# A change to a kernel

A Trainium2 kernel in raw Bass. Each change is traced through the code before it is run; then its result is given, and at the end why.

## The inputs

From the reference program:

~~~python
kernel_name = 'mk_conv_seq_d1_conv_nchw256_f40d03'
_drawn_inputs = setup_inputs
def setup_inputs(seed: int = 0):
    np.random.seed(seed)
    _w = jnp.asarray
    def _rec_inputs():
        import jax
        import jax.numpy as jnp
        _gk = jax.random.key(seed)
        x = 7.22e-05 + 1 * jax.random.normal(jax.random.fold_in(_gk, 1), (16, 256, 64, 32), jnp.float32)
        return x
    x = _rec_inputs()
    def _L0_conv_setup():
        import jax, jax.numpy as jnp
        import numpy as np
        B, C, H, W = (16, 256, 64, 32)
        HID = C // 8
        NEG = -9000000000000000.0
        def _spatial_adj(h, w):
            ii, jj = np.meshgrid(np.arange(h), np.arange(w), indexing='ij')
            pi, pj = (ii.reshape(-1), jj.reshape(-1))
            di = np.abs(pi[:, None] - pi[None, :])
            dj = np.abs(pj[:, None] - pj[None, :])
            return (di <= 1) & (dj <= 1) & ~((di == 0) & (dj == 0))
        def _channel_adj(c):
            i = np.arange(c)
            return np.abs(i[:, None] - i[None, :]) == 1
        def _bn_relu(y, g, b, m, v):
            inv = g / jnp.sqrt(v + 1e-05)
            return jax.nn.relu(y * inv[:, None, None] + (b - m * inv)[:, None, None])
        key = jax.random.key(seed)
        ks = jax.random.split(key, 12)
        return {'x': jax.random.normal(ks[0], (B, C, H, W), dtype=jnp.float32), 'wa': jax.random.normal(ks[1], (HID, C), dtype=jnp.float32) * 0.05, 'ga': jax.random.uniform(ks[2], (HID,), dtype=jnp.float32) + 0.5, 'ba': jax.random.normal(ks[3], (HID,), dtype=jnp.float32) * 0.1, 'ma': jnp.zeros((HID,), dtype=jnp.float32), 'va': jnp.ones((HID,), dtype=jnp.float32), 'ws': jax.random.normal(ks[4], (HID, C), dtype=jnp.float32) * 0.05, 'gs': jax.random.uniform(ks[5], (HID,), dtype=jnp.float32) + 0.5, 'bs': jax.random.normal(ks[6], (HID,), dtype=jnp.float32) * 0.1, 'ms': jnp.zeros((HID,), dtype=jnp.float32), 'vs': jnp.ones((HID,), dtype=jnp.float32), 'gama': jax.random.uniform(ks[7], (1,), dtype=jnp.float32)}
    _L0_conv_all = _L0_conv_setup()
    _L0_conv_in = {k: v for k, v in _L0_conv_all.items() if k in ('wa', 'ga', 'ba', 'ma', 'va', 'ws', 'gs', 'bs', 'ms', 'vs', 'gama', )}
    del _L0_conv_all
    return {
        "x": x,
        "L0_conv_wa": _L0_conv_in["wa"],
        "L0_conv_ga": _L0_conv_in["ga"],
        "L0_conv_ba": _L0_conv_in["ba"],
        "L0_conv_ma": _L0_conv_in["ma"],
        "L0_conv_va": _L0_conv_in["va"],
        "L0_conv_ws": _L0_conv_in["ws"],
        "L0_conv_gs": _L0_conv_in["gs"],
        "L0_conv_bs": _L0_conv_in["bs"],
        "L0_conv_ms": _L0_conv_in["ms"],
        "L0_conv_vs": _L0_conv_in["vs"],
        "L0_conv_gama": _L0_conv_in["gama"],
    }
def setup_inputs(seed=0):
    import zlib
    import numpy as np
    out = dict(_drawn_inputs(seed))
    spreads = {'L0_conv_ma': (0.0, 0.1),
     'L0_conv_va': (1.0, 0.6),
     'L0_conv_ms': (0.0, 0.3),
     'L0_conv_vs': (1.0, 0.594)}
    factors = {}
    for name, (base, spread) in spreads.items():
        noise = np.random.default_rng([zlib.crc32(name.encode()), seed]).standard_normal(out[name].shape)
        drawn = base * np.exp(spread * noise) if base else spread * noise
        out[name] = jnp.asarray(drawn.astype(out[name].dtype))
    for name, factor in factors.items():
        out[name] = (out[name] * factor).astype(out[name].dtype)
    return out
~~~

## The kernel

This version passes the check below.

~~~python
from contextlib import ExitStack
import concourse.bass as bass
from concourse import mybir
B, C, H, W = 16, 256, 64, 32
HID = C // 8
P = 128
HALF = C // P
N = H * W
QUARTERS = P // HID
QR = H // QUARTERS
QN = QR * W
WIN = 4 * W
KEYS = WIN // 2
GROUPS = N // WIN
GQ = GROUPS // QUARTERS
STEPS = B * QUARTERS
XBUFS = 3
KEYBUFS = 3
BLENDS = 4
NEG = -9000000000000000.0
TOP = 3.0e38
BLOCK = 64
BAND = BLOCK + 1
SHIFT = 96
SIDES, PAIRS, POWERS = 100, 104, 108
EVEN, ODD = 5 * KEYS, 4 * KEYS
HALVES = N // 2
C_ID, C_DOWN = 0, P
C_BAND = 2 * P
C_END = C_BAND + 3 * BAND
C_MASK = C_END + 4
C_ALL = C_MASK + 3 * WIN
TAIL = STEPS - 2
V_GAMA = 8
def graph_attention(nc, x, x_t, x_near, w_t, vectors, constants, out):
    fp32, bf16 = mybir.dt.float32, mybir.dt.bfloat16
    ALU = mybir.AluOpType
    ACT = mybir.ActivationFunctionType
    AX = mybir.AxisListType
    x_img = x.rearrange("b (p h) r w -> b p h (r w)", h=HALF)
    out_img = out.rearrange("b (p h) r w -> b p h (r w)", h=HALF)
    ctx = ExitStack()
    with ctx:
        def sb(name, shape, dt=fp32):
            return ctx.enter_context(nc.sbuf_tensor(name, shape, dt))
        def bank(name):
            return ctx.enter_context(nc.psum_tensor(name, [P, 512], fp32))
        def sem(name):
            return ctx.enter_context(nc.semaphore(name))
        xs = [sb(f"x{j}", [P, HALF, N + 4 * W]) for j in range(XBUFS)]
        near = [sb(f"near{j}", [P, QUARTERS, HALF, QN]) for j in range(2)]
        upper = [sb(f"upper{j}", [P, GROUPS + 1, C]) for j in range(KEYBUFS)]
        const = sb("const", [P, C_ALL])
        zeros_b = sb("zeros_b", [P, QN], bf16)
        wt = sb("wt", [P, HALF, 2 * HID])
        vec = sb("vec", [P, 9])
        bn = sb("bn", [P, 8, 2])
        mix = sb("mix", [P, 2])
        warm = sb("warm", [P, 1])
        query = [sb(f"query{j}", [P, QN]) for j in range(2)]
        key = [sb(f"key{j}", [P, 3 * KEYS + 2 * EVEN]) for j in range(2)]
        neg_max = [sb(f"neg_max{i}", [P, GQ]) for i in range(2)]
        row_sum = [sb(f"row_sum{i}", [P, GQ]) for i in range(2)]
        row_inv = [sb(f"row_inv{i}", [P, GQ]) for i in range(2)]
        probs = [sb(f"probs{i}", [P, GQ, WIN]) for i in range(2)]
        probs_t = [sb(f"probs_t{i}", [P, GQ * P]) for i in range(2)]
        band = sb("band", [P, 3, BAND])
        gram = sb("gram", [P, 1])
        pair_max = sb("pair_max", [P, 2])
        gram_d = sb("gram_d", [P, 2, 2])
        pair_sum = sb("pair_sum", [P, 2])
        pair_inv = sb("pair_inv", [P, 2])
        catt = sb("catt", [P, 2, 2])
        elu = [sb(f"elu{i}", [P, HALF, QN]) for i in range(2)]
        blend = [sb(f"blend{i}", [P, HALF, QN]) for i in range(BLENDS)]
        tr = bank("tr")
        score = [bank(f"score{i}") for i in range(2)]
        gb = bank("gb")
        pairs = gb[:, PAIRS:PAIRS + 4].rearrange("p (s l) -> p s l", l=2)
        powers = gb[:, POWERS:POWERS + 4].rearrange("p (s l) -> p s l", l=2)
        z = [[bank(f"z{i}{h}") for h in range(HALF)] for i in range(2)]
        def projections(b):
            return (gb, gb, gb) if b else (z[0][0], z[0][1], z[1][0])
        vec_in = sem("vec_in")
        wt_in = sem("wt_in")
        masks_in = sem("masks_in")
        ident_in = sem("ident_in")
        x_in = [[sem(f"x_in{j}{i}") for i in range(2)] for j in range(XBUFS)]
        near_in = [[sem(f"near_in{j}{q}") for q in range(QUARTERS)] for j in range(2)]
        upper_in = [[sem(f"upper_in{j}{i}") for i in range(2)] for j in range(KEYBUFS)]
        stored = [sem(f"stored{i}") for i in range(BLENDS)]
        pads_done = sem("pads_done")
        zeros_done = sem("zeros_done")
        bn_step = sem("bn_step")
        bn_var = sem("bn_var")
        bn_root = sem("bn_root")
        bn_done = sem("bn_done")
        z_open = sem("z_open")
        query_done = sem("query_done")
        query_out = sem("query_out")
        odd_done = sem("odd_done")
        odd_out = sem("odd_out")
        even_done = sem("even_done")
        even_out = sem("even_out")
        score_done = sem("score_done")
        max_done = sem("max_done")
        exp_done = sem("exp_done")
        inv_done = sem("inv_done")
        norm_done = sem("norm_done")
        pt_done = sem("pt_done")
        pt_out = sem("pt_out")
        gram_done = sem("gram_done")
        gram_step = sem("gram_step")
        gram_side = sem("gram_side")
        shift_done = sem("shift_done")
        gram_ready = sem("gram_ready")
        gram_exp = sem("gram_exp")
        catt_done = sem("catt_done")
        product_done = sem("product_done")
        mix_done = sem("mix_done")
        z_half = sem("z_half")
        z_done = sem("z_done")
        ez_done = sem("ez_done")
        elu_done = sem("elu_done")
        gama_done = sem("gama_done")
        keep_done = sem("keep_done")
        blend_done = sem("blend_done")
        tail_done = sem("tail_done")
        block = ctx.enter_context(nc.Block())
        ident = const[:, C_ID:C_ID + P]
        def real(s):
            return 0 <= s < STEPS
        def cols(q):
            return slice(W + q * QN, W + (q + 1) * QN)
        @block.sync
        def _(sp):
            def load_x(b, i):
                if b >= XBUFS:
                    s = (b - XBUFS) * QUARTERS + 2 * i + 1
                    sp.wait_ge(even_done, b - XBUFS + 1)
                    sp.wait_ge(product_done, 2 * s + 2)
                    sp.wait_ge(keep_done, s + 1)
                sp.dma_start(xs[b % XBUFS][:, :, W + i * HALVES:W + (i + 1) * HALVES],
                             x_img[b][:, :, i * HALVES:(i + 1) * HALVES]).then_inc(x_in[b % XBUFS][i], 16)
            def load_near(b, q):
                if b >= 2:
                    sp.wait_ge(mix_done, 2 * ((b - 2) * QUARTERS + q) + 2)
                sp.dma_start(near[b % 2][:, q, :, :], x_near[b, q]).then_inc(near_in[b % 2][q], 16)
            def load_by_key(b, i):
                if b >= KEYBUFS:
                    sp.wait_ge(z_done, (b - KEYBUFS) * QUARTERS + 2 * i + 2)
                part = slice(i * GROUPS // 2, (i + 1) * GROUPS // 2 + i)
                sp.dma_start(upper[b % KEYBUFS][:, part, :], x_t[b][:, part, :]).then_inc(upper_in[b % KEYBUFS][i], 16)
            def store(s):
                b, q = s // QUARTERS, s % QUARTERS
                if s < TAIL:
                    sp.wait_ge(blend_done, s + 1)
                    sp.dma_start(out_img[b, :, :, q * QN:(q + 1) * QN], blend[s % BLENDS][:, :, :])\
                        .then_inc(stored[s % BLENDS], 16)
                else:
                    for h in range(HALF):
                        sp.wait_ge(tail_done, 2 * (s - TAIL) + h + 1)
                        sp.dma_start(out_img[b, :, h, q * QN:(q + 1) * QN], blend[s % BLENDS][:, h, :])\
                            .then_inc(stored[s % BLENDS], 16)
            sp.dma_start(const[:, 0:C_BAND], constants[:, 0:C_BAND]).then_inc(ident_in, 16)
            load_x(0, 0)
            load_x(0, 1)
            load_by_key(0, 0)
            load_by_key(0, 1)
            sp.dma_start(const[:, C_BAND:], constants[:, C_BAND:]).then_inc(masks_in, 16)
            sp.wait_ge(odd_done, 1)
            load_near(0, 0)
            load_x(1, 0)
            load_x(1, 1)
            sp.wait_ge(score_done, 2)
            for q in range(1, QUARTERS):
                load_near(0, q)
            load_by_key(1, 0)
            for t in range(STEPS + 2):
                b, q = t // QUARTERS, t % QUARTERS
                if real(t):
                    sp.wait_ge(score_done, t - t % 2 + 2)
                    if t > 0:
                        sp.wait_ge(pt_done, t)
                if t == 1:
                    load_by_key(1, 1)
                if q % 2 == 1 and b + 2 < B:
                    load_by_key(b + 2, q // 2)
                if q % 2 == 0 and b + 2 < B:
                    load_x(b + 2, q // 2)
                if t > 0 and real(t):
                    sp.wait_ge(z_half, t)
                if b + 1 < B:
                    load_near(b + 1, q)
                if real(t - 2):
                    store(t - 2)
            for i in range(BLENDS):
                sp.wait_ge(stored[i], 16 * (STEPS // BLENDS + (i >= TAIL % BLENDS)))
        @block.gpsimd
        def _(pool):
            def keep_x(s):
                b, q = s // QUARTERS, s % QUARTERS
                if s == 0:
                    pool.wait_ge(bn_var, 1)
                pool.wait_ge(x_in[b % XBUFS][q // 2], 16 * (b // XBUFS + 1))
                if s >= BLENDS:
                    pool.wait_ge(stored[s % BLENDS], 16 * (s // BLENDS))
                nc.gpsimd.tensor_scalar(blend[s % BLENDS][:, :, :], xs[b % XBUFS][:, :, cols(q)], mix[:, 0:1],
                                        0.0 if s < TAIL else mix[:, 1:2],
                                        ALU.mult, ALU.add).then_inc(keep_done, 1)
            def add_elu(s):
                pool.wait_ge(elu_done, 2 * s + 2)
                nc.gpsimd.tensor_scalar(elu[s % 2][:, :, :], elu[s % 2][:, :, :], vec[:, V_GAMA:V_GAMA + 1], mix[:, 1:2],
                                        ALU.mult, ALU.add).then_inc(gama_done, 1)
                pool.wait_ge(keep_done, s + 1)
                pool.wait_ge(gama_done, s + 1)
                nc.gpsimd.tensor_tensor(blend[s % BLENDS][:, :, :], elu[s % 2][:, :, :], blend[s % BLENDS][:, :, :],
                                        ALU.add).then_inc(blend_done, 1)
            for j in range(XBUFS):
                nc.gpsimd.memset(xs[j][:, :, 0:W], 0.0).then_inc(pads_done, 1)
                nc.gpsimd.memset(xs[j][:, :, W + N:N + 2 * W], 0.0).then_inc(pads_done, 1)
            pool.wait_ge(bn_done, 1)
            for t in range(STEPS + 2):
                if real(t - 1):
                    keep_x(t - 1)
                if 0 <= t - 2 < TAIL:
                    add_elu(t - 2)
        @block.scalar
        def _(act):
            def move_query(b):
                act.wait_ge(query_done, b + 1)
                nc.scalar.activation(query[b % 2][:, :], projections(b)[0][:, :], ACT.Relu, bias=bn[:, 7, 0:1],
                                     scale=bn[:, 6, 0:1]).then_inc(query_out, 1)
            def move_odd(b):
                act.wait_ge(odd_done, b + 1)
                nc.scalar.activation(key[b % 2][:, EVEN:EVEN + ODD], projections(b)[1][:, 0:ODD], ACT.Relu,
                                     bias=bn[:, 7, 1:2], scale=bn[:, 6, 1:2]).then_inc(odd_out, 1)
            def move_even(b):
                act.wait_ge(even_done, b + 1)
                nc.scalar.activation(key[b % 2][:, 0:EVEN], projections(b)[2][:, 0:EVEN], ACT.Relu,
                                     bias=bn[:, 7, 1:2], scale=bn[:, 6, 1:2]).then_inc(even_out, 1)
            def exp_scores(s):
                act.wait_ge(max_done, s + 1)
                for v in range(GQ):
                    at = score[s % 2][:, v * WIN:(v + 1) * WIN]
                    last = nc.scalar.activation(at, at, ACT.Exp, bias=neg_max[s % 2][:, v:v + 1], scale=-1.0, accum_out=row_sum[s % 2][:, v:v + 1])
                last.then_inc(exp_done, 1)
            def exp_gram(b):
                act.wait_ge(gram_ready, b + 1)
                nc.scalar.activation(powers, gram_d[:, :, :], ACT.Exp).then_inc(gram_exp, 1)
            def move_probs(s):
                act.wait_ge(pt_done, s + 1)
                if s >= 2:
                    act.wait_ge(z_done, s - 1)
                nc.scalar.activation(probs_t[s % 2][:, :], tr[:, :], ACT.Copy).then_inc(pt_out, 1)
            def weigh_own(s, h):
                b, q = s // QUARTERS, s % QUARTERS
                act.wait_ge(catt_done, b + 1)
                if s < 2:
                    act.wait_ge(z_open, 1)
                if s >= 2:
                    act.wait_ge(elu_done, 2 * (s - 2) + h + 1)
                nc.scalar.activation(z[s % 2][h][:, :], xs[b % XBUFS][:, 1 - h, cols(q)], ACT.Identity,
                                     scale=catt[:, h, 1 - h:2 - h], bias=1.0).then_inc(product_done, 1)
            def exp_z(s, h):
                act.wait_ge(z_done, s + 1)
                if s >= 2:
                    act.wait_ge(blend_done, s - 1)
                nc.scalar.activation(elu[s % 2][:, h, :], z[s % 2][h][:, :], ACT.Exp, bias=-1.0)\
                    .then_inc(ez_done, 1)
            act.dma_start(vec[:, :], vectors).then_inc(vec_in, 16)
            act.dma_start(wt[:, :, :], w_t).then_inc(wt_in, 16)
            act.wait_ge(bn_var, 1)
            nc.scalar.activation(bn[:, 1, :], bn[:, 0, :], ACT.Sqrt).then_inc(bn_root, 1)
            nc.scalar.activation(warm[:, :], bn[:, 0, 0:1], ACT.Exp)
            act.wait_ge(bn_done, 1)
            move_query(0)
            move_odd(0)
            move_even(0)
            for t in range(STEPS + 2):
                b, q = t // QUARTERS, t % QUARTERS
                ahead = b + 1 < B
                if q == 1 and ahead:
                    move_odd(b + 1)
                if q == 3 and ahead:
                    move_even(b + 1)
                if q == 2 and real(t - 1):
                    move_probs(t - 1)
                for h in range(HALF):
                    if real(t - 2):
                        exp_z(t - 2, h)
                if q != 2 and real(t - 1):
                    move_probs(t - 1)
                if q == 0 and b < B:
                    exp_gram(b)
                if real(t):
                    exp_scores(t)
                for h in range(HALF):
                    if real(t):
                        weigh_own(t, h)
                if q == 1 and ahead:
                    move_query(b + 1)
        @block.vector
        def _(dve):
            steps = [0]
            def chain(ins):
                steps[0] += 1
                ins.then_inc(bn_step, 1)
                dve.wait_ge(bn_step, steps[0])
            gram_steps = [0]
            def then(ins):
                gram_steps[0] += 1
                ins.then_inc(gram_step, 1)
                dve.wait_ge(gram_step, gram_steps[0])
            def maxima(s):
                dve.wait_ge(score_done, s + 1)
                q = s % QUARTERS
                for v in range(GQ):
                    kind = 0 if q == 0 and v == 0 else 2 if q == QUARTERS - 1 and v == GQ - 1 else 1
                    mask = const[:, C_MASK + kind * WIN:C_MASK + (kind + 1) * WIN]
                    at = score[s % 2][:, v * WIN:(v + 1) * WIN]
                    last = nc.vector.tensor_tensor_reduce(at, at, mask, -1.0, TOP, ALU.add, ALU.min, neg_max[s % 2][:, v:v + 1])
                last.then_inc(max_done, 1)
            def normalise(s):
                dve.wait_ge(exp_done, s + 1)
                nc.vector.reciprocal(row_inv[s % 2][:, :], row_sum[s % 2][:, :]).then_inc(inv_done, 1)
                dve.wait_ge(inv_done, s + 1)
                if s >= 2:
                    dve.wait_ge(pt_done, s - 1)
                nc.vector.tensor_tensor(probs[s % 2][:, :, :], score[s % 2][:, :].rearrange("p (v m) -> p v m", m=WIN),
                                        row_inv[s % 2][:, :].unsqueeze(2).to_broadcast([P, GQ, WIN]),
                                        ALU.mult).then_inc(norm_done, 1)
            def mix_channels(s, h):
                b, q = s // QUARTERS, s % QUARTERS
                dve.wait_ge(near_in[b % 2][q], 16 * (b // 2 + 1))
                dve.wait_ge(product_done, 2 * s + h + 1)
                zh = z[s % 2][h]
                nc.vector.scalar_tensor_tensor(zh[:, :], near[b % 2][:, q, h, :], catt[:, h, h:h + 1],
                                               zh[:, :], ALU.mult, ALU.add).then_inc(mix_done, 1)
            def elu_out(s, h):
                dve.wait_ge(ez_done, 2 * s + h + 1)
                to = elu[s % 2][:, h, :] if s < TAIL else z[s % 2][h][:, :]
                nc.vector.scalar_tensor_tensor(to, elu[s % 2][:, h, :], 1.0, z[s % 2][h][:, :],
                                               ALU.min, ALU.max).then_inc(elu_done, 1)
            def add_tail(s, h):
                dve.wait_ge(elu_done, 2 * s + h + 1)
                dve.wait_ge(keep_done, s + 1)
                nc.vector.scalar_tensor_tensor(blend[s % BLENDS][:, h, :], z[s % 2][h][:, :], vec[:, V_GAMA:V_GAMA + 1],
                                               blend[s % BLENDS][:, h, :], ALU.mult, ALU.add).then_inc(tail_done, 1)
            def gram_pick(b):
                dve.wait_ge(gram_done, b + 1)
                then(nc.vector.tensor_tensor(band[:, :, :], const[:, C_BAND:C_BAND + 3 * BAND]
                                             .rearrange("p (l k) -> p l k", l=3),
                                             gb[:, 0:BAND].unsqueeze(1).to_broadcast([P, 3, BAND]),
                                             ALU.mult))
                then(nc.vector.reduce_sum(gb[:, SIDES:SIDES + 3], band[:, :, :], AX.X))
                nc.vector.tensor_copy(gram[:, :], gb[:, SIDES:SIDES + 1]).then_inc(gram_side, 1)
            def gram_softmax_in(b):
                dve.wait_ge(shift_done, b + 1)
                nc.vector.tensor_tensor(gb[:, PAIRS:PAIRS + 3], gb[:, SIDES:SIDES + 3], const[:, C_END:C_END + 3], ALU.add)
                then(nc.vector.tensor_tensor(gb[:, PAIRS + 3:PAIRS + 4], gb[:, SHIFT:SHIFT + 1],
                                             const[:, C_END + 3:C_END + 4], ALU.add))
                then(nc.vector.reduce_max(pair_max[:, :], pairs, AX.X))
                nc.vector.tensor_tensor(gram_d[:, :, :], pairs,
                                        pair_max[:, :].unsqueeze(2).to_broadcast([P, 2, 2]),
                                        ALU.subtract).then_inc(gram_ready, 1)
            def gram_softmax_out(b):
                dve.wait_ge(gram_exp, b + 1)
                then(nc.vector.reduce_sum(pair_sum[:, :], powers, AX.X))
                then(nc.vector.reciprocal(pair_inv[:, :], pair_sum[:, :]))
                nc.vector.tensor_tensor(catt[:, :, :], powers,
                                        pair_inv[:, :].unsqueeze(2).to_broadcast([P, 2, 2]),
                                        ALU.mult).then_inc(catt_done, 1)
            nc.vector.memset(zeros_b[:, :], 0.0).then_inc(zeros_done, 1)
            dve.wait_ge(vec_in, 16)
            part = vec[:, 0:8].rearrange("p (s n) -> p n s", s=2)
            chain(nc.vector.tensor_scalar(bn[:, 0, :], part[:, 3, :], 1e-5, None, ALU.add))
            nc.vector.tensor_scalar(mix[:, 0:1], vec[:, 8:9], -1.0, 1.0, ALU.mult, ALU.add)
            nc.vector.tensor_scalar(mix[:, 1:2], vec[:, 8:9], -1.0, None, ALU.mult).then_inc(bn_var, 1)
            dve.wait_ge(bn_root, 1)
            chain(nc.vector.reciprocal(bn[:, 2, :], bn[:, 1, :]))
            chain(nc.vector.tensor_tensor(bn[:, 3, :], bn[:, 0, :], bn[:, 2, :], ALU.mult))
            chain(nc.vector.tensor_tensor(bn[:, 4, :], bn[:, 1, :], bn[:, 3, :], ALU.add))
            chain(nc.vector.tensor_scalar(bn[:, 3, :], bn[:, 4, :], 0.5, None, ALU.mult))
            chain(nc.vector.reciprocal(bn[:, 5, :], bn[:, 3, :]))
            chain(nc.vector.tensor_tensor(bn[:, 6, :], part[:, 0, :], bn[:, 5, :], ALU.mult))
            chain(nc.vector.tensor_tensor(bn[:, 2, :], part[:, 2, :], bn[:, 6, :], ALU.mult))
            nc.vector.tensor_tensor(bn[:, 7, :], part[:, 1, :], bn[:, 2, :], ALU.subtract).then_inc(bn_done, 1)
            dve.wait_ge(masks_in, 16)
            gram_pick(0)
            for t in range(STEPS + 2):
                b, q = t // QUARTERS, t % QUARTERS
                ahead = b + 1 < B
                if q > 0 and real(t):
                    maxima(t)
                for h in range(HALF):
                    if real(t - 2):
                        elu_out(t - 2, h)
                    if TAIL <= t - 2 < STEPS:
                        add_tail(t - 2, h)
                    if q == 0 and h == 0 and b < B:
                        gram_softmax_in(b)
                        maxima(t)
                        gram_softmax_out(b)
                if q == 3 and ahead:
                    gram_pick(b + 1)
                if real(t):
                    normalise(t)
                for h in range(HALF):
                    if real(t):
                        mix_channels(t, h)
        @block.tensor
        def _(pe):
            def mm(o, l, r, start, stop, **kw):
                return nc.tensor.matmul(o, l, r, start=start, stop=stop, skip_group_check=True, **kw)
            def project_query(b):
                xb = xs[b % XBUFS]
                if b > 0:
                    pe.wait_ge(odd_out, b + 1)
                for h in range(HALF):
                    for q in range(QUARTERS):
                        last = mm(projections(b)[0][q * HID:(q + 1) * HID, :], wt[:, h, 0:HID], xb[:, h, cols(q)],
                                  h == 0, h == HALF - 1, tile_position=(0, q * HID))
                last.then_inc(query_done, 1)
            def project_odd(b):
                xb, pj = xs[b % XBUFS], projections(b)[1]
                for i in range(2):
                    pe.wait_ge(x_in[b % XBUFS][i], 16 * (b // XBUFS + 1))
                if b > 0:
                    pe.wait_ge(catt_done, b)
                for h in range(HALF):
                    for q in range(QUARTERS):
                        odd = xb[:, h, q * QN + 2 * W:(q + 1) * QN + 2 * W].rearrange("p (v m) -> p v m", m=WIN)[:, :, 0:KEYS]
                        last = mm(pj[q * HID:(q + 1) * HID, 0:ODD], wt[:, h, HID:], odd,
                                  h == 0, h == HALF - 1, tile_position=(0, q * HID))
                last.then_inc(odd_done, 1)
            def project_even(b):
                xb = xs[b % XBUFS]
                if b > 0:
                    pe.wait_ge(query_out, b + 1)
                for h in range(HALF):
                    for q in range(QUARTERS):
                        even = xb[:, h, q * QN:(q + 1) * QN + WIN].rearrange("p (v m) -> p v m", m=WIN)[:, :, 0:KEYS]
                        last = mm(projections(b)[2][q * HID:(q + 1) * HID, 0:EVEN], wt[:, h, HID:], even,
                                  h == 0, h == HALF - 1, tile_position=(0, q * HID))
                last.then_inc(even_done, 1)
            def gram_band(b):
                if b > 0:
                    pe.wait_ge(even_out, b + 1)
                for i in range(2):
                    pe.wait_ge(upper_in[b % KEYBUFS][i], 16 * (b // KEYBUFS + 1))
                for g in range(GROUPS + 1):
                    keys = upper[b % KEYBUFS][0:P if g < GROUPS else KEYS, g, :]
                    for blk in range(P // BLOCK):
                        mine, other = blk * BLOCK, P + blk * BLOCK - 1
                        last = mm(gb[mine:mine + BLOCK, 0:BAND], keys[:, mine:mine + BLOCK], keys[:, other:other + BAND],
                                  g == 0, g == GROUPS, tile_position=(0, mine))
                last.then_inc(gram_done, 1)
            def shift_gram(b):
                pe.wait_ge(gram_side, b + 1)
                mm(gb[:, SHIFT:SHIFT + 1], const[:, C_DOWN:C_DOWN + P], gram[:, 0:1], True, True)\
                    .then_inc(shift_done, 1)
            def scores(s):
                b, q = s // QUARTERS, s % QUARTERS
                pe.wait_ge(even_out, b + 1)
                if s > 0:
                    pe.wait_ge(norm_done, s)
                for v in range(GQ):
                    for c in range(2):
                        e0, step = (v + c) * KEYS, EVEN - c * KEYS
                        for i in range(2):
                            rows = slice((q + i) * HID, (q + i + 1) * HID)
                            keys = key[b % 2][rows, e0:e0 + 2 * step].rearrange("p (s m) -> p s m", m=step)[:, :, 0:KEYS]
                            last = mm(score[i][c * KEYS:(c + 1) * KEYS, v * WIN:(v + 1) * WIN],
                                      query[b % 2][rows, v * WIN + c * KEYS:v * WIN + (c + 1) * KEYS], keys,
                                      True, True, tile_position=((q + i) * HID, c * KEYS))
                last.then_inc(score_done, 2)
            def transpose_probs(s):
                pe.wait_ge(norm_done, s + 1)
                if s > 0:
                    pe.wait_ge(pt_out, s)
                for v in range(GQ):
                    last = nc.tensor.transpose(tr[:, v * P:(v + 1) * P], probs[s % 2][:, v, :], ident)
                last.then_inc(pt_done, 1)
            def z_sums(s, phase):
                b, q = s // QUARTERS, s % QUARTERS
                if phase == 0:
                    pe.wait_ge(pt_out, s + 1)
                    pe.wait_ge(mix_done, 2 * s + 2)
                else:
                    pe.wait_ge(z_half, s + 1)
                pt = probs_t[s % 2]
                def add(row, h, g, lo, hi):
                    return mm(z[s % 2][h][:, lo:hi], upper[b % KEYBUFS][row:row + KEYS, GQ * q + g, h * P:(h + 1) * P],
                              pt[row:row + KEYS, lo:hi], False, True, tile_position=(row, 0))
                even, odd = phase, 1 - phase
                add(0, even, 0, 0, KEYS)
                for g in range(GQ):
                    add(64, odd, g, g * WIN, (g + 1) * WIN)
                    last = add(0, even, g + 1, g * WIN + KEYS, min((g + 1) * WIN + KEYS, QN))
                last.then_inc(z_done if phase else z_half, 1)
            pe.wait_ge(zeros_done, 1)
            for _ in range(34):
                mm(z[1][1][:, :], zeros_b[:, 0:P], zeros_b[:, :], True, True)
            pe.wait_ge(pads_done, 2 * XBUFS)
            pe.wait_ge(wt_in, 16)
            project_odd(0)
            project_query(0)
            project_even(0)
            gram_band(0)
            pe.wait_ge(even_out, 1)
            for i in range(2):
                for h in range(HALF):
                    last = mm(z[i][h][:, :], zeros_b[:, 0:P], zeros_b[:, :], True, True)
            last.then_inc(z_open, 1)
            pe.wait_ge(ident_in, 16)
            for t in range(STEPS + 1):
                b, q = t // QUARTERS, t % QUARTERS
                ahead = b + 1 < B
                if real(t - 1):
                    transpose_probs(t - 1)
                if q == 0 and b < B:
                    shift_gram(b)
                if q % 2 == 0 and real(t):
                    scores(t)
                if q == 1 and ahead:
                    project_query(b + 1)
                if q == 3 and ahead:
                    gram_band(b + 1)
                if real(t - 1):
                    z_sums(t - 1, 0)
                    z_sums(t - 1, 1)
                if q == 0 and ahead:
                    project_odd(b + 1)
                if q == 2 and ahead:
                    project_even(b + 1)
def shape_constants():
    import numpy as np
    const = np.zeros((P, C_ALL), np.float32)
    i = np.arange(P)
    const[i, C_ID + i] = 1.0
    const[i[1:], C_DOWN + i[:-1]] = 1.0
    const[i, C_BAND + i % BLOCK] = 1.0
    const[0, C_BAND] = 0.0
    for n in range(1, 3):
        const[i, C_BAND + n * BAND + i % BLOCK + 1] = 1.0
    const[0, C_END] = NEG
    const[P - 1, C_END + 3] = NEG
    kind, query_row, query_col = i // KEYS, (i // W) % 2 + 1, i % W
    key_row, key_col = np.arange(WIN) // W, np.arange(WIN) % W
    key_row = (key_row + 2 * kind[:, None]) % 4
    di = abs(query_row[:, None] - key_row)
    dj = abs(query_col[:, None] - key_col)
    near = (di <= 1) & (dj <= 1) & ~((di == 0) & (dj == 0))
    for n in range(3):
        inside = np.ones((P, WIN), bool)
        if n == 0:
            inside &= ~((kind[:, None] == 0) & (key_row == 0))
        if n == 2:
            inside &= ~((kind[:, None] == 1) & (key_row == 3))
        const[:, C_MASK + n * WIN:C_MASK + (n + 1) * WIN] = np.where(near & inside, 0.0, NEG)
    return const
def kernel(**inputs):
    import numpy as np
    import concourse.bacc as bacc
    from concourse.bass_utils import run_bass_kernel_spmd
    a = {name.replace("L0_conv_", ""): np.asarray(v) for name, v in inputs.items()}
    w_t = np.concatenate([a["wa"], a["ws"]], axis=0).T.reshape(P, HALF, 2 * HID)
    norms = np.stack([a[n + s] for s in "as" for n in "gbmv"], axis=1)
    vectors = np.concatenate([np.tile(norms, (QUARTERS, 1)), np.tile(a["gama"].reshape(1, 1), (P, 1))], axis=1)
    keys = np.pad(a["x"].reshape(B, C, N), ((0, 0), (0, 0), (W, (GROUPS + 1) * WIN - W - N)))
    keys = keys.reshape(B, P, HALF, GROUPS + 1, WIN).transpose(0, 4, 3, 2, 1).reshape(B, WIN, GROUPS + 1, C)
    beside = np.pad(a["x"].reshape(B, C, N), ((0, 0), (1, 1), (0, 0)))
    beside = np.stack([beside[:, 0:C:2], beside[:, 3:C + 2:2]], axis=2)
    beside = beside.reshape(B, P, HALF, QUARTERS, QN).transpose(0, 3, 1, 2, 4)
    arrays = {"x_dram": a["x"], "x_t_dram": keys, "x_near_dram": beside, "w_dram": w_t, "vectors_dram": vectors,
              "constants_dram": shape_constants()}
    arrays = {name: np.ascontiguousarray(v) for name, v in arrays.items()}
    nc = bacc.Bacc("TRN2", target_bir_lowering=False, num_devices=1)
    args = [nc.dram_tensor(name, v.shape, mybir.dt.from_np(v.dtype), kind="ExternalInput").ap()
            for name, v in arrays.items()]
    out = nc.dram_tensor("out_dram", (B, C, H, W), mybir.dt.float32, kind="ExternalOutput").ap()
    graph_attention(nc, *args, out)
    result = run_bass_kernel_spmd(nc, [arrays], core_ids=[0])
    return result.results[0]["out_dram"]
~~~

## The check

Each version is built for the chip and then run in the instruction-level simulator with its race detector on. The run must end, and the outputs must be finite and agree with the reference within bounds. A version can fail by a data race, a semaphore race, a deadlock, NaN or inf, wrong values, a read of memory that it has not written, or a refusal by the build. The simulator fills memory that was never written with NaN and refuses most reads of bytes that still belong to an earlier tile. The race detector takes semaphore waits and drains, with what follows from them, as order. Queue order serves between TensorE's matmuls and transposes, except in the row-tile case below; on another engine it does not order a compute instruction's write after an earlier compute instruction's read, whatever the distance. It also counts as data races, when nothing orders them, two engines on one PSUM bank and 32-partition quadrant, reads included; two matmuls from different row tiles of one tiling mode into one bank and quadrant; and two Pool instructions in which different Q7 cores both read or both write the same 16 partitions, the cores being counted from each operand's start partition. A wait on an engine's compute instruction covers its earlier compute instructions. Most reads of SBUF or PSUM bytes last written under another tensor's name are refused, padding included.

## Change 1, to the kernel above

~~~diff
--- before.py
+++ after.py
@@ -188,12 +188,13 @@
                     load_by_key(b + 2, q // 2)
                 if q % 2 == 0 and b + 2 < B:
                     load_x(b + 2, q // 2)
+                if real(t - 3):
+                    store(t - 3)
                 if t > 0 and real(t):
                     sp.wait_ge(z_half, t)
                 if b + 1 < B:
                     load_near(b + 1, q)
-                if real(t - 2):
-                    store(t - 2)
+            store(STEPS - 1)
             for i in range(BLENDS):
                 sp.wait_ge(stored[i], 16 * (STEPS // BLENDS + (i >= TAIL % BLENDS)))
         @block.gpsimd
@@ -499,6 +500,9 @@
                     add(64, odd, g, g * WIN, (g + 1) * WIN)
                     last = add(0, even, g + 1, g * WIN + KEYS, min((g + 1) * WIN + KEYS, QN))
                 last.then_inc(z_done if phase else z_half, 1)
+            def keep_warm():
+                for _ in range(4):
+                    mm(gb[:, :], zeros_b[:, 0:P], zeros_b[:, :], True, True)
             pe.wait_ge(zeros_done, 1)
             for _ in range(34):
                 mm(z[1][1][:, :], zeros_b[:, 0:P], zeros_b[:, :], True, True)
@@ -534,6 +538,8 @@
                     project_odd(b + 1)
                 if q == 2 and ahead:
                     project_even(b + 1)
+                if b == B - 1 and q < QUARTERS - 1:
+                    keep_warm()
 def shape_constants():
     import numpy as np
     const = np.zeros((P, C_ALL), np.float32)
~~~

### Trace

1. The hunks in order.
 - Sync, removal: `store(t - 2)` at the end of each trip goes away.
 - Sync, addition: `store(t - 3)` now sits before the `z_half` wait, and one `store(STEPS - 1)` follows the loop. Touched: `blend`, `stored`, `blend_done`, `tail_done`, and the order relative to the loads.
 - PE, new helper `keep_warm`: four matmuls of `zeros_b` into all of `gb[:, :]` with start True and no wait or increment.
 - PE, call: at the end of trips with `b == B - 1 and q < QUARTERS - 1`, that is t = 60, 61, 62.

2. Store count. STEPS = 64, so the loop runs t = 0..65. `real(t - 3)` holds for t = 3..65, giving stores 0..62, and the extra line gives 63. Each step is stored once. TAIL = 62: `stored[0]` and `stored[1]` get 16 stores each; slots 2 and 3 get 15 plus two half stores, 17. The final waits are 256, 256, 272, 272, which agrees.

3. Can the later store deadlock? `keep_x(s)` waits for `stored[s % BLENDS]` from store(s-4). Store(t-3) feeds keep_x(t+1), on Pool trip t+2.
 - At t = 10, sync waits `score_done` 12 and `pt_done` 10, possibly load_x(4,1), then `blend_done` 8 for store(7).
 - add_elu(7) runs on Pool trip 9, after keep_x(8), which needs store(4), issued on sync trip 7.
 - The scores at t = 10 need norm_done 10, which does not depend on a later store.
 - load_x(4,1) has s = 7, so it needs keep_done 8 and product_done 16, both earlier work.
 - First trips: t = 0..2 store nothing, and keep_x needs none until s = 4, on Pool trip 5; store(0) is issued on sync trip 3.
 - Last: store(62) at t = 65 waits tail_done 1 and 2; store(63) waits 3 and 4. No cycle appears.

4. Did loads lean on the removed position? Loads at trip t used to follow store(t-3); load_x and load_by_key now follow only store(t-4). load_x carries `even_done`, `product_done` and `keep_done`, covering the PE, ACT and Pool readers of `xs`. load_by_key carries `z_done` for the last step reading that part. load_near still follows store(t-3) and has its own `mix_done`. Those waits close the question.

5. Operands of `keep_warm`: `zeros_b` is [128, 512] bf16, written by the memset behind `zeros_done`, which PE awaited. Stationary 128 columns and output 512 fp32 make one bank, the shape of the opening 34 matmuls, so they are legal.

6. Who else uses `gb` around t = 60? PE trip 60: transpose_probs(59), shift_gram(15), scores(60), z_sums(59), then keep_warm, `ahead` being False. shift_gram increments `shift_done` to 16. That lets DVE run gram_softmax_in(15): it reads `gb[:, SIDES:SIDES + 3]` and `gb[:, SHIFT:SHIFT + 1]` and writes `gb[:, PAIRS:...]`. ACT then writes `powers`, which lies in `gb`, and gram_softmax_out(15) reads it before incrementing `catt_done` to 16.

7. Does any PE wait between shift_gram(15) and keep_warm cover these accesses?
 - scores(60): `even_out` 16 and `norm_done` 60, the latter from normalise(59) on DVE trip 59, before gram_softmax_in(15).
 - z_sums(59): `pt_out` 60 comes from move_probs(59), which ACT runs on trip 60 before `exp_gram(b)`. `mix_done` 120 comes from mix_channels(59) on DVE trip 59. `z_half` 60 is PE's own.
 None reaches the DVE or ACT accesses of trip 60. For earlier images project_odd stands there with `pe.wait_ge(catt_done, b)`; keep_warm has no counterpart.

8. Consequence: the first zero matmul into `gb` is unordered against DVE reads and writes and an ACT write in the same bank and quadrants. The Trainium skill's PSUM page says two engines in one bank and quadrant at once raise a collision, and the hardware does not arbitrate. The zeros could also erase SIDES, SHIFT, PAIRS or powers before use.

9. Trips 61 and 62: transpose_probs(60) waits `norm_done` 61. normalise(60) follows gram_softmax_out(15) on DVE, which had waited `gram_exp`. Those calls are ordered, and nobody uses `gb` afterwards. Only the t = 60 call is exposed.

10. Forecast: the store move holds. The t = 60 zero matmuls into `gb` have no order with the last image's channel softmax on DVE and ACT. That missing order exists on every schedule, so the detector should report a data race; wrong channel weights would be a later and schedule-dependent symptom.

Verdict before the run: it fails with a data race (chance of passing: 3 in 100).

### Result

The version failed with a data race.

~~~text
PsumBankConflict: PSUM bank conflict (core 0): PE WRITE(gb) and the earlier DVE READ(gb) both use PSUM bank 3, partitions 0-31, and nothing orders them: the earlier instruction is DVE instruction #1017 and engine PE is only synchronized with DVE instructions through #1001.
Prior Instruction I-4113 : DVE TensorTensor wait:S[gram_step]>=96 out=[dt.float32@catt_set:[[4, 128], [1, 4]]] in=[dt.float32@gb_set+108:[[512, 128], [1, 4]], dt.float32@pair_inv_set:[[2, 128], [1, 2], [0, 2]]] op=AluOpType.mult  update:S[catt_done]++1
Current Instruction I-7512 :  PE Matmult out=[dt.float32@gb_set:[[512, 128], [1, 512]]] in=[dt.bfloat16@zeros_b_set:[[512, 128], [1, 512]], dt.bfloat16@zeros_b_set:[[512, 128], [1, 128]]] start_tensor_calc=True stop_tensor_calc=True tile_size=(128, 128) tile_position=(0, 0) 
~~~

## Trying a fix

Steps 6 to 8 found this: Matmult I-7512 is the first zero matmul of `keep_warm`, and I-4113, DVE #1017, is the `catt` multiply of `gram_softmax_out(15)` reading `powers` in bank 3. PE had order with DVE only through #1001; the repair can supply `catt_done` at 16.

~~~diff
--- before.py
+++ after.py
@@ -502,4 +502,5 @@
                 last.then_inc(z_done if phase else z_half, 1)
             def keep_warm():
+                pe.wait_ge(catt_done, B)
                 for _ in range(4):
                     mm(gb[:, :], zeros_b[:, 0:P], zeros_b[:, :], True, True)
~~~

The wait covers DVE's last use of `gb` and, through `gram_exp`, the ACT write of `powers`. `catt_done` ends at 16, one per image. It needs only `shift_gram(15)` and `scores(60)` from PE, both issued earlier in trip 60, so no cycle closes. In trips 61 and 62 it already holds. The remaining risk is a fault in the moved stores that the race hid; their counts and order appear sound. Chance of passing: 95 in 100.

The patched version passed the check.

The run confirms the patched version in the simulator, moved stores included; it was not run on a chip. The patch cures the fault. It gives up overlap of the t = 60 zero matmuls with the last channel softmax. The wait could also stand at the call. The forecast's "needs only `shift_gram(15)` and `scores(60)` from PE" is false: ACT runs `move_probs(59)` before `exp_gram(15)`, so `transpose_probs(59)`, also issued earlier, is needed.

## Why change 1 failed

The deciding rule, two engines on one bank and quadrant without order, comes from the check and the Trainium skill's PSUM page. Before the change, `project_odd(b + 1)` waited `pe.wait_ge(catt_done, b)` with its own b, and after `shift_gram(15)` PE wrote `gb` no more. A chip is exposed too: overlap raises PSUM_COLLISION, and zeros landing early would erase the softmax data (not run).

The trace in hindsight. The trace's forecast was right. Step 7 decided it, by showing that the PE waits before `keep_warm` all stop short of trip 60's softmax; step 8 then drew the consequence. The message confirms one DVE read; the ACT write and the other DVE accesses of steps 6 and 8 are not named by it. The patched version keeps the moved `store` lines and passes, which bears out steps 2 to 4 in the simulator.

To carry over. When filler matmuls are added into a PSUM bank and quadrant that vector or scalar work also uses, check that a PE wait covers that work's last access before them, above all in the final iteration, where the usual next writer and its wait are skipped.
